# A change to a kernel

A Trainium2 kernel in raw Bass. Each change is traced through the code before it is run; then its result is given, and at the end why.

## The inputs

From the reference program:

~~~python
kernel_name = 'mk_prb_d2_jaxref_r4_60d1b3'
~~~

The reference program's inputs, by name, type and shape:

~~~text
L0_attn_x: float32 [2, 2048, 256]
L0_attn_W_z: float32 [256, 256]
L0_attn_W_params: float32 [96, 256]
L0_attn_conv_w: float32 [256, 1, 4]
L0_attn_W_dt: float32 [256, 64]
L0_attn_b_dt: float32 [256]
L0_attn_A_log: float32 [256, 16]
L0_attn_D: float32 [256]
L0_attn_W_out: float32 [256, 256]
L0_ffn_controller: float32 [256, 16, 4]
L0_ffn_f1: float32 [256, 16, 4, 64]
L0_ffn_f2: float32 [16, 4, 64, 256]
L0_ffn_bias: float32 [16, 4, 64]
L1_attn_fw_Win: float32 [256, 1024]
L1_attn_fw_convw: float32 [512, 4]
L1_attn_fw_convb: float32 [512]
L1_attn_fw_Wx: float32 [512, 48]
L1_attn_fw_Wdt: float32 [16, 512]
L1_attn_fw_bdt: float32 [512]
L1_attn_fw_Alog: float32 [512, 16]
L1_attn_fw_D: float32 [512]
L1_attn_fw_Wout: float32 [512, 256]
L1_attn_bw_Win: float32 [256, 1024]
L1_attn_bw_convw: float32 [512, 4]
L1_attn_bw_convb: float32 [512]
L1_attn_bw_Wx: float32 [512, 48]
L1_attn_bw_Wdt: float32 [16, 512]
L1_attn_bw_bdt: float32 [512]
L1_attn_bw_Alog: float32 [512, 16]
L1_attn_bw_D: float32 [512]
L1_attn_bw_Wout: float32 [512, 256]
L1_attn_fwn_w: float32 [256]
L1_attn_fwn_b: float32 [256]
L1_attn_fin_w: float32 [256]
L1_attn_fin_b: float32 [256]
L1_attn_ff_W1: float32 [256, 512]
L1_attn_ff_b1: float32 [512]
L1_attn_ff_W2: float32 [512, 256]
L1_attn_ff_b2: float32 [256]
L1_ffn_W_exp: float32 [256, 1024]
L1_ffn_b_exp: float32 [1024]
L1_ffn_up_weights: float32 [10, 512, 2, 2]
L1_ffn_up_bias: float32 [1024]
L1_ffn_down_weights: float32 [10, 512, 2, 2]
L1_ffn_W_con: float32 [1024, 256]
L1_ffn_b_con: float32 [256]
L1_ffn_down_bias: float32 [256]
~~~

## The kernel

This version passes the check below. Parts that the changes do not touch are left out, as marked.

~~~python
from contextlib import ExitStack
import concourse.bass as bass
from concourse import mybir
ALU = mybir.AluOpType
ACT = mybir.ActivationFunctionType
F32 = mybir.dt.float32
BF16 = mybir.dt.bfloat16
AX = mybir.AxisListType
P = 128
E = 256
C = E // P
B = 2
L = 2048
T = B * L
TT = 512
TC = 1024
NS = 16
KC = 4
PAD = KC - 1
# ... lines 20 to 23 left out
EPS = 1e-5
ds = bass.ds
class Mem:
    used = []
    def __init__(self, nc, ctx, tag):
        self.nc, self.ctx, self.tag = nc, ctx, tag
    def sb(self, name, shape, dt=F32):
        return self.ctx.enter_context(self.nc.sbuf_tensor(f"{self.tag}_{name}", shape, dt))
    def ps(self, name, shape, dt=F32):
        return self.ctx.enter_context(self.nc.psum_tensor(f"{self.tag}_{name}", shape, dt))
    def sem(self, name):
        Mem.used.append(self.nc.alloc_semaphore(name=f"{self.tag}_{name}"))
        return Mem.used[-1]
# ... lines 37 to 39 left out
    Mem.used = []
# ... lines 41 to 43 left out
        zeroed, step = m.sem("zeroed"), m.sem("step")
        block = ctx.enter_context(nc.Block())
        @block.vector
        def _(dve):
            dve.memset(k.mean[:], 1.0 / E)
            dve.memset(k.xn[:, :, :, 0:PAD], 0.0)
            dve.memset(k.xn[:, :, :, PAD + L:LP], 0.0).then_inc(zeroed, 1)
        @block.gpsimd
        def _(pool):
            pool.memset(k.ident[:], 0.0).then_inc(step, 1)
            pool.wait_ge(step, 1)
            pool.affine_select(out=k.ident[:], in_=k.ident[:], compare_op=ALU.not_equal, fill=1.0,
                               base=0, pattern=[[-1, P]], channel_multiplier=1).then_inc(step, 1)
# ... lines 57 to 62 left out
def layernorm(nc, k, src, load=None, save=None, before=None):
    with ExitStack() as ctx:
        m = Mem(nc, ctx, "ln" if load is not None else "ln1")
        stat, var = m.ps("mean", [P, 2, TT]), m.ps("var", [P, 2, TT])
        sq = m.sb("sq", [P, 2, C, TT])
        logv, r0, r2, ra, rstd = (m.sb(n, [P, 2, TT]) for n in ("logv", "r0", "r2", "ra", "rstd"))
        half_mean = m.sb("half_mean", [P, P])
        epst = m.sb("eps", [P, 1])
        PB = L // TT
        set_up, mean_ready, centred = m.sem("set_up"), m.sem("mean_ready"), m.sem("centred")
        squared, var_ready, root, root_ready = m.sem("squared"), m.sem("var_ready"), m.sem("root"), m.sem("root_ready")
        logged, newton, normed, saved = m.sem("logged"), m.sem("newton"), m.sem("normed"), m.sem("saved")
        loaded = [m.sem(f"loaded{q}") for q in range(PB)] if load is not None else None
        if before is not None:
            before.place(m)
        block = ctx.enter_context(nc.Block())
# ... lines 79 to 96 left out
        def _(sp):
            if load is not None:
                def body(b):
                    for q in range(PB):
                        sp.wait_ge(centred, b * (q + 2) + 1)
                        sp.dma_start(src[:, :, ds(b * L + q * TT, TT)],
                                     load.rearrange("(c p) t -> p c t", p=P)[:, :, ds(b * L + q * TT, TT)]
                                     ).then_inc(loaded[q], 16)
                over_batches(sp, body)
            if before is not None:
                def body(b):
                    for q in range(PB):
                        before.load(sp, b * PB + q, b * (PB // 2) + q // 2, q % 2)
                over_batches(sp, body)
        @block.gpsimd
        def _(pool):
            pool.sem_inc(normed, 2)
            def body(b):
                for q in range(PB):
                    i = b * PB + q
                    if save is not None:
                        pool.wait_ge(before.added, 2 + (i + 1))
                        pool.dma_start(save.rearrange("(c p) t -> p c t", p=P)[:, :, ds(b * L + q * TT, TT)],
                                       src[:, :, ds(b * L + q * TT, TT)]).then_inc(saved, 16)
                    pool.wait_ge(newton, 4 + 2 * i + 2)
                    for c in range(C):
                        xs = k.xn[:, c, b, ds(PAD + q * TT, TT)]
                        ins = pool.tensor_tensor(xs, xs, rstd[:, q % 2, :], ALU.mult)
                    ins.then_inc(normed, 1)
            over_batches(pool, body)
            if save is not None:
                pool.wait_ge(saved, 16 * B * PB)
# ... lines 129 to 189 left out
                def centre(q):
                    i = b * PB + q
                    dve.wait_ge(mean_ready, i + 1)
                    for c in range(C):
                        ins = dve.scalar_tensor_tensor(
                            out=k.xn[:, c, b, ds(PAD + q * TT, TT)], in0=src[:, c, ds(b * L + q * TT, TT)], scalar=-0.5,
                            in1=stat[:, q % 2, :], op0=ALU.mult, op1=ALU.add)
                    ins.then_inc(centred, 1)
# ... lines 198 to 213 left out
        banks = m.ps("banks", [P, 8, TT])
        self.banks = banks
# ... lines 216 to 263 left out
        ea, neg_a, mask, keep = (m.sb(n, [P, C * NS]) for n in ("ea", "neg_a", "mask", "keep"))
        den, rec, reff, rsum = (m.sb(n, [P, C * NS]) for n in ("den", "rec", "reff", "rsum"))
        rsum_t = m.sb("rsum_t", [NS, C, P])
        one = m.sb("one", [P, 1])
# ... lines 268 to 278 left out
        banks = r.banks
# ... lines 280 to 298 left out
        block = ctx.enter_context(nc.Block())
        def part(x, g, first=0):
# ... lines 301 to 645 left out
def experts0(nc, k, acc):
    GS, SL, F = 16, 64, 64
# ... lines 648 to 650 left out
    EG = 8
    NE = SL // EG
    KEPT = 4
# ... lines 654 to 656 left out
        perm_t = Mem(nc, keep, "exp").sb("perm_t", [P, T])
# ... lines 658 to 671 left out
            banks = m.ps("banks", [P, 8, TT])
# ... lines 673 to 681 left out
            def _(sp):
                ctl = a["controller"].rearrange("(c p) m -> p c m", p=P)
                for dst, src in ((ctrl[:, :, 0:SL], ctl), (ctrl[:, :, SL:P], ctl), (bias[:], a["bias"]),
                                 (tie[:], a["tie"])):
                    sp.dma_start(dst, src).then_inc(loaded, 16)
                first = a["f1"].rearrange("(c p) (e s) f -> p c e s f", p=P, s=EG)
                second = a["f2"].rearrange("(e q two) f d -> (two f) e q d", e=NE, two=2)
                for n in range(B * NE):
                    e, j = n % NE, n % 2
                    if n >= 2:
                        sp.wait_ge(in_ready, n - 1)
                    sp.dma_start(f1[:, j], first[:, :, e]).then_inc(f1_loaded[j], 16)
                    if n >= 2:
                        sp.wait_ge(fill_ready, 2 * (n - 1))
                    sp.dma_start(f2[:, j], second[:, e]).then_inc(f2_loaded[j], 16)
            @block.gpsimd
            def _(pool):
                for n in range(B * NE):
                    b, e = n // NE, n % NE
                    for h in range(2):
                        r = (2 * n + h) % KEPT
                        pool.wait_ge(act_kept, 2 * n + h + 1)
                        pool.wait_ge(dve_kept, 2 * n + h + 1)
                        pool.dma_start(z[b, :, e * EG + h * 4:e * EG + h * 4 + 4, :], inter[:, r]).then_inc(stored[r], 16)
                for r in range(KEPT):
                    pool.wait_ge(stored[r], 16 * (2 * B * NE // KEPT))
# ... lines 708 to 788 left out
                def relu(n):
                    j = n % 2
                    dve.wait_ge(in_ready, n + 1)
                    if n >= 2:
                        dve.wait_ge(fill_ready, 2 * (n - 1))
                    at = n % NE * (EG // 2)
                    dve.tensor_tensor(inner[:, j], hidden[j].rearrange("p (s g) -> p s g", g=P),
                                      bias[:, at:at + EG // 2].unsqueeze(2).broadcast_to([P, EG // 2, P]),
                                      ALU.add).then_inc(biased, 1)
                    dve.wait_ge(biased, n + 1)
                    dve.tensor_scalar(inner[:, j], inner[:, j], 0.0, None, ALU.max).then_inc(inner_ready, 1)
# ... lines 800 to 914 left out
        self.acc, self.perm_t, self.z, self.ident = acc, perm_t, z, ident
# ... lines 916 to 981 left out
def mixer1(nc, k):
# ... lines 983 to 987 left out
    SLOTS, HR = 4, 3
# ... lines 989 to 1014 left out
    with ExitStack() as ctx:
# ... lines 1016 to 1021 left out
        centre = m.sb("centre", [P, 2, P])
        wsum = m.sb("wsum", [P, MB])
        one, eps, zero = m.sb("one", [P, 1]), m.sb("eps", [P, 1]), m.sb("zero", [P, PAD])
# ... lines 1025 to 1036 left out
        res, sq = m.sb("res", [P, 2, C, TT]), m.sb("sq", [P, C, TT])
        yf = lin.rearrange("p (c t) -> p c t", c=C)
        logv, r0 = (m.sb(n, [P, TT]) for n in ("logv", "r0"))
        mid = sq[0:32, 0, :].bitcast(BF16)
        banks = m.ps("banks", [P, 8, TT])
# ... lines 1042 to 1055 left out
        stored, yf_loaded = [m.sem(f"stored{j}") for j in range(2)], m.sem("yf_loaded")
        LOADS = 19 * 16
        block = ctx.enter_context(nc.Block())
# ... lines 1059 to 1160 left out
        def _(pool):
            def times_u(p, g, hf):
                pool.wait_ge(soft_done, p * MB + g + 1)
                pool.wait_ge(u_ready, p * MB + g + 1)
                ins = pool.tensor_tensor(half(dtu[:, g, :], hf), half(dt[:, g, :], hf), half(u[:, p % 2, g, :], hf), ALU.mult)
# ... lines 1166 to 1175 left out
            def drives(un, hf):
# ... lines 1177 to 1182 left out
                ins = pool.tensor_tensor(half(side_in[:, 2, :], hf), half(spread[:, i % SLOTS, :], hf),
# ... lines 1184 to 1203 left out
        def _(act):
            def save_state(un):
# ... lines 1206 to 1209 left out
                last = h[:, un % HR, 0:1] if way(p) else h[:, un % HR, TC - 1:TC]
                act.activation(state[:, at:at + 1], last, ACT.Copy)
            def decays(un):
# ... lines 1213 to 1217 left out
                act.activation(drive[un % 2] if pooled(un) else side_in[:, un % 2, :], dt[:, at // NS, :], ACT.Exp,
                               scale=neg_a[:, way(p), at:at + 1]).then_inc(decay_ready, 1)
            def keep_xi(p, g, hf):
                base = 0 if way(p) else PAD
# ... lines 1222 to 1236 left out
            def first_tap(p, g):
                j, key = g % 2, ("xi", p, g, 1)
                act.wait_ge(free[steps.bank(*key)], steps.full(*key))
                if p >= 2:
                    last = ("out", p - 2, 1, 1)
                    act.wait_ge(full[steps.bank(*last)], steps.full(*last))
                x0 = PAD if way(p) else 0
                act.activation(u[:, p % 2, g, :], x[:, j, x0:x0 + TC], ACT.Identity, bias=small[:, way(p), 0, g:g + 1],
                               scale=taps[:, way(p), g, 0:1]).then_inc(tap0, 1)
# ... lines 1246 to 1281 left out
            def soft_in(p, g):
# ... lines 1283 to 1287 left out
                bias = small[:, way(p), 1, g:g + 1]
# ... lines 1289 to 1394 left out
        def _(dve):
            def centre_wout(count):
# ... lines 1397 to 1400 left out
                for g in range(MB):
                    ins = dve.tensor_scalar(wout[:, g, :], wout[:, g, :], wsum[:, g:g + 1], None, ALU.add)
# ... lines 1403 to 1412 left out
            def rest_of(p, hf):
# ... lines 1414 to 1417 left out
                dve.tensor_tensor(half(rest, hf), side_bank(*key)[0:32, :], half(parts[0:32, p % 2, :], hf),
                                  ALU.subtract).then_inc(free[steps.bank(*key)], 1)
            def less_mid(p):
                dve.wait_ge(mid_ready, p + 1)
                dve.tensor_tensor(rest, rest, mid, ALU.subtract).then_inc(rest_less, 1)
            def soft(p, g, part):
                i = p * MB + g
                if part == 0:
                    dve.wait_ge(one_more, i + 1)
                    dve.scalar_tensor_tensor(out=dt[:, g, :], in0=dt[:, g, :], scalar=-1.0, in1=ex, op0=ALU.add,
                                             op1=ALU.subtract).then_inc(soft_step, 1)
                if part == 1:
                    dve.wait_ge(log_done, i + 1)
                    dve.wait_ge(soft_step, 2 * i + 1)
                    dve.tensor_tensor(dtu[:, g, :], dtu[:, g, :], dt[:, g, :], ALU.subtract).then_inc(soft_step, 1)
# ... lines 1433 to 1442 left out
            def near_root(p, hf):
                i, key = 2 * p + hf, ("var", p, hf)
                dve.wait_ge(root_ready, i + 1)
                dve.scalar_tensor_tensor(out=logv[:], in0=side_bank(*key), scalar=EPS, in1=logv[:], op0=ALU.add,
                                         op1=ALU.mult).then_inc(free[steps.bank(*key)], 1)
            def root_of(p, hf):
                key = ("var", p, hf)
                dve.wait_ge(free[steps.bank(*key)], steps.full(*key))
                dve.scalar_tensor_tensor(out=logv[:], in0=logv[:], scalar=-3.0, in1=r0[:], op0=ALU.add,
                                         op1=ALU.mult).then_inc(newton, 1)
            def normed(p, hf, c):
                i = 2 * p + hf
                dve.wait_ge(newton, i + 1)
                dve.wait_ge(res_kept, 2 * i + c + 1)
                ins = dve.scalar_tensor_tensor(out=res[:, hf, c, :], in0=res[:, hf, c, :], scalar=norm_s[:, 0, c:c + 1],
                                               in1=logv[:], op0=ALU.mult, op1=ALU.mult)
                if way(p):
                    ins.then_inc(scaled, 1)
                elif c == C - 1:
                    ins.then_inc(y_out, 1)
            def joined(p, hf, c):
# ... lines 1464 to 1466 left out
                dve.wait_ge(scaled, 2 * i + c + 1)
                dve.wait_ge(yf_loaded, 16 * (i + 1))
                ins = dve.scalar_tensor_tensor(out=res[:, hf, c, :], in0=res[:, hf, c, :], scalar=norm_s[:, 1, c:c + 1],
                                               in1=yf[:, c, :], op0=ALU.add, op1=ALU.add)
                if c == C - 1:
                    ins.then_inc(y_out, 1)
# ... lines 1473 to 1513 left out
            dve.wait_ge(loaded, LOADS)
# ... lines 1515 to 1528 left out
            def scans(un):
# ... lines 1530 to 1539 left out
                step = slice(None, None, -1) if way(p) else slice(None)
# ... lines 1541 to 1550 left out
        def _(pe):
# ... lines 1552 to 1587 left out
            def project(p, c, hf, part):
                bank = into("out", p, c, hf) if part == 0 else side_bank("out", p, c, hf)
                if part == 0:
                    pe.wait_ge(gated, (p + 1) * MB)
                    pe.wait_ge(wout_ready, way(p) + 1)
# ... lines 1593 to 1650 left out
            pe.wait_ge(loaded, LOADS)
            pe.wait_ge(setup, 1)
            for hf in range(2):
                mm = pe.matmul(y_bank[:, hf, :], k.ident[:], win[:, 0, 0:TT], start=True, stop=True)
            mm.then_inc(y_opened, 1)
            for p in range(-1, NP + 1):
                for s in slots(p):
                    un = unit_no(p, 0, s)
                    if un == 0:
                        spread_b(0)
                    if 0 <= un and un + 1 < NU and not pooled(un + 1):
                        spread_b(un + 1)
                    late = un % NS == 2
                    if 2 <= un < NU + 2 and not late:
                        add(un - 2)
                    side(p, s)
                    if 2 <= un < NU + 2 and late:
                        add(un - 2)
H = 1024
# ... lines 1670 to 1722 stand in the diff
                    ins = dve.tensor_copy(swap[:, n, :].rearrange("p (a two s) -> p a two s", two=2, s=s)[:, :, side, :],
# ... lines 1724 to 1963 stand in the diff
    Mem.used = []
    with ExitStack() as ctx:
        m = Mem(nc, ctx, "kept")
        k = Kept()
        k.ident = m.sb("ident", [P, P])
        k.mean = m.sb("mean", [P, P])
        k.sel = m.sb("sel", [96, NS, P], BF16)
        k.xn = m.sb("xn", [P, C, B, LP])
        k.a = a
        k.x1 = nc.dram_tensor("x1_scratch", (E, T), F32, kind="Internal").ap()
        k.yf, k.y = (nc.dram_tensor(n, (E, L + T), F32, kind="Internal").ap() for n in ("fw_scratch", "both_scratch"))
        constants(nc, k)
        with ExitStack() as first:
            acc = Mem(nc, first, "first").sb("acc", [P, C, T])
# ... lines 1978 to 1982 left out
        last(nc, k, out)
def _factors(w, upward):
    import numpy as np
    i = np.arange(H)
    own, cross = [], []
    for stage in range(LANE + ACROSS):
# ... lines 1989 to 1993 left out
        cross.append(leaves if (stage < LANE) == upward else arrives)
    order = list(range(LANE + ACROSS)) if upward else list(range(LANE + ACROSS))[::-1]
    return [np.stack([v[n].reshape(HB, P).T for n in order], axis=1) for v in (own, cross)]
def _laid_out(i):
# ... lines 1998 to 2000 left out
    def cols(name):
        return arr(name).reshape(-1, P).T
    a = {"xT": arr("L0_attn_x").transpose(2, 0, 1).reshape(E, T),
# ... lines 2004 to 2009 left out
    for way in ("fw", "bw"):
# ... lines 2011 to 2036 left out
~~~

## The check

Each version is built for the chip and then run in the instruction-level simulator with its race detector on. The run must end, and the outputs must be finite and agree with the reference within bounds. A version can fail by a data race, a semaphore race, a deadlock, NaN or inf, wrong values, a read of memory that it has not written, or a refusal by the build. The simulator fills memory that was never written with NaN and refuses most reads of bytes that still belong to an earlier tile. The race detector takes semaphore waits and drains, with what follows from them, as order. Queue order serves between TensorE's matmuls and transposes, except in the row-tile case below; on another engine it does not order a compute instruction's write after an earlier compute instruction's read, whatever the distance. It also counts as data races, when nothing orders them, two engines on one PSUM bank and 32-partition quadrant, reads included; two matmuls from different row tiles of one tiling mode into one bank and quadrant; and two Pool instructions in which different Q7 cores both read or both write the same 16 partitions, the cores being counted from each operand's start partition. A wait on an engine's compute instruction covers its earlier compute instructions. Most reads of SBUF or PSUM bytes last written under another tensor's name are refused, padding included.

## Change 1, to the kernel above

~~~diff
--- before.py
+++ after.py
@@ -1670,53 +1670,194 @@
 HB = H // P
 LANE = 7
 ACROSS = 3
-def butterflies(nc, k, up, down, spare, fac, loads):
+def last(nc, k, out):
+    FF = 512
+    FB = FF // P
+    NT = T // TT
+    W = E + 1
+    SLOT_STEPS = (0, 12, 11, 11, 11, 11, 0, 0)
+    a = k.a
     with ExitStack() as ctx:
-        m = Mem(nc, ctx, "fly")
+        m = Mem(nc, ctx, "fin")
+        up, down, spare = (m.sb(n, [P, HB, W]) for n in ("up", "down", "spare"))
+        fac = m.sb("fac", [P, 4, LANE + ACROSS, HB])
         swap, mat = m.sb("swap", [P, LANE, P]), m.sb("mat", [P, 4, P])
-        banks = m.ps("banks", [P, 4, TT])
-        swapped, half, mat_ready = m.sem("swapped"), m.sem("half"), m.sem("mat_ready")
-        turned, kept = m.sem("turned"), m.sem("kept")
-        scaled, crossed, ready = ([m.sem(f"{n}{w}") for w in range(2)] for n in ("scaled", "crossed", "ready"))
-        width = up.shape[2]
-        filled = m.sem("filled")
-        loaded = [m.sem(f"loaded{n}") for n in range(3)]
+        up_b, w_up = m.sb("up_b", [P, HB]), m.sb("w_up", [P, C, H])
+        w1, w2, b1 = m.sb("w1", [P, C, FF]), m.sb("w2", [P, FB, E]), m.sb("b1", [P, FB])
+        vec, add_b = m.sb("vec", [P, 5, C]), m.sb("add_b", [P, C])
+        y, x1 = m.sb("y", [P, 2, C, TT]), m.sb("x1", [P, 2, C, TT])
+        f, g, sq = m.sb("f", [P, FB, TT]), m.sb("g", [P, HB, TT]), m.sb("sq", [P, C, TT])
+        base = m.sb("base", [P, NT, C, TT])
+        logv, r0, ra, rstd = (m.sb(n, [P, TT]) for n in ("logv", "r0", "ra", "rstd"))
+        eps = m.sb("eps", [P, 1])
+        banks = m.ps("banks", [P, 8, TT])
+        (fac_loaded, down_loaded, up_loaded, w1_loaded, w2_loaded, filled, swapped, half, mat_ready, turned, kept, w_turned,
+         w_ready, biased, f_ready, f_kept, ff_ready, summed, mean_ready, centred, squared, var_ready, logged, root_ready,
+         newton, finished, up_ready, g_ready, down_ready, o_ready) = (m.sem(n) for n in (
+             "fac_loaded down_loaded up_loaded w1_loaded w2_loaded filled swapped half mat_ready turned kept w_turned "
+             "w_ready biased f_ready f_kept ff_ready summed mean_ready centred squared var_ready logged root_ready "
+             "newton finished up_ready g_ready down_ready o_ready").split())
+        scaled, crossed = ([m.sem(f"{n}{w}") for w in range(2)] for n in ("scaled", "crossed"))
+        y_loaded, x1_loaded = ([m.sem(f"{n}{j}") for j in range(2)] for n in ("y_loaded", "x1_loaded"))
+        stored = m.sem("stored")
         block = ctx.enter_context(nc.Block())
         way = [(up, 0, LANE, 0), (down, ACROSS, 0, 2)]
+        lane_steps = [(n, j) for n in range(LANE) for j in range(HB)]
+        begun = [sum(SLOT_STEPS[:i]) for i in range(NT + 1)]
         def buffers(w, n):
             return (way[w][0], spare) if n % 2 == 0 else (spare, way[w][0])
-        def across_act(act, w):
-            for n in range(ACROSS):
-                a, b = buffers(w, n)
-                if n:
-                    act.wait_ge(crossed[w], n * HB)
-                for j in range(HB):
-                    act.activation(b[:, j, :], a[:, j, :], ACT.Copy,
-                                   scale=fac[:, way[w][3], way[w][2] + n, j:j + 1]).then_inc(scaled[w], 1)
-        def across_dve(dve, w):
-            for n in range(ACROSS):
-                a, b = buffers(w, n)
-                stride = 1 << (n if w == 0 else ACROSS - 1 - n)
-                if n:
-                    dve.wait_ge(crossed[w], n * HB)
-                for j in range(HB):
-                    dve.wait_ge(scaled[w], n * HB + j + 1)
-                    dve.scalar_tensor_tensor(out=b[:, j, :], in0=a[:, j ^ stride, :],
-                                             scalar=fac[:, way[w][3] + 1, way[w][2] + n, j:j + 1], in1=b[:, j, :],
-                                             op0=ALU.mult, op1=ALU.add).then_inc(crossed[w], 1)
-            dve.wait_ge(crossed[w], ACROSS * HB)
-            dve.tensor_copy(way[w][0][:], spare[:]).then_inc(ready[w], 1)
+        def token_tile(ap, i, shift):
+            return ap.rearrange("(c p) t -> p c t", p=P)[:, :, shift + i * TT:shift + (i + 1) * TT]
         @block.sync
         def _(sp):
+            def load_y(i):
+                if i >= 2:
+                    sp.wait_ge(summed, i - 1)
+                sp.dma_start(y[:, i % 2], token_tile(k.y, i, L)).then_inc(y_loaded[i % 2], 16)
+            def load_x1(i):
+                if i >= 2:
+                    sp.wait_ge(finished, i - 1)
+                sp.dma_start(x1[:, i % 2], token_tile(k.x1, i, 0)).then_inc(x1_loaded[i % 2], 16)
             sp.wait_ge(filled, 1)
-            for group, signal in zip(loads, loaded):
-                for dst, src in group:
-                    sp.dma_start(dst, src).then_inc(signal, 16)
-            for group, signal in zip(loads, loaded):
-                sp.wait_ge(signal, 16 * len(group))
+            sp.dma_start(w1[:], a["W1"].rearrange("(c p) m -> p c m", p=P)).then_inc(w1_loaded, 16)
+            load_y(0)
+            for dst, src in ((b1[:], a["b1"]), (vec[:], a["vec"]), (up_b[:], a["up_bias"])):
+                sp.dma_start(dst, src).then_inc(w1_loaded, 16)
+            sp.dma_start(fac[:], a["factors"]).then_inc(fac_loaded, 16)
+            sp.dma_start(down[:, :, 0:E], a["W_con"].rearrange("(j p) e -> p j e", p=P)).then_inc(down_loaded, 16)
+            sp.dma_start(w2[:], a["W2"].rearrange("(c p) m -> p c m", p=P)).then_inc(w2_loaded, 16)
+            load_y(1)
+            sp.dma_start(up[:], a["exp"].rearrange("(j p) e -> p j e", p=P)).then_inc(up_loaded, 16)
+            load_x1(0)
+            load_x1(1)
+            for i in range(2, NT):
+                load_y(i)
+                load_x1(i)
+            for i in range(NT):
+                sp.wait_ge(o_ready, i + 1)
+                sp.dma_start(token_tile(out, i, 0), base[:, i]).then_inc(stored, 16)
+            sp.wait_ge(stored, 16 * NT)
+        @block.scalar
+        def _(act):
+            def across(w):
+                for n in range(ACROSS):
+                    src, dst = buffers(w, n)
+                    if n:
+                        act.wait_ge(crossed[w], n * HB)
+                    for j in range(HB):
+                        act.activation(dst[:, j, :], src[:, j, :], ACT.Copy,
+                                       scale=fac[:, way[w][3], way[w][2] + n, j:j + 1]).then_inc(scaled[w], 1)
+            def lanes(i):
+                for s in range(begun[i], begun[i + 1]):
+                    j = lane_steps[s][1]
+                    for w in range(2):
+                        act.wait_ge(turned, 2 * s + w + 1)
+                        act.activation(way[w][0][:, j, :], banks[:, w, 0:W], ACT.Copy).then_inc(kept, 1)
+            def relu(i, h):
+                act.wait_ge(f_ready, FB * i + h + 1)
+                if i:
+                    act.wait_ge(ff_ready, i)
+                act.activation(f[:, h, :], banks[:, 2 + h % 2, :], ACT.Relu, bias=b1[:, h:h + 1]).then_inc(f_kept, 1)
+            def square(i):
+                act.wait_ge(centred, i + 1)
+                if i:
+                    act.wait_ge(var_ready, i)
+                act.activation(sq[:], base[:, i], ACT.Square).then_inc(squared, 1)
+            def root(i):
+                act.wait_ge(var_ready, i + 1)
+                if i:
+                    act.wait_ge(finished, i)
+                act.activation(logv[:], banks[:, 7, :], ACT.Ln, bias=eps[:, 0:1]).then_inc(logged, 1)
+                act.wait_ge(logged, i + 1)
+                act.activation(r0[:], logv[:], ACT.Exp, scale=-0.5).then_inc(root_ready, 1)
+            act.preload_act_table_set("natural_log_exp_and_others")
+            act.wait_ge(w1_loaded, 64)
+            act.wait_ge(filled, 1)
+            for i in range(NT):
+                if i == NT - 1:
+                    across(0)
+                for h in range(FB):
+                    relu(i, h)
+                if i == 0:
+                    act.wait_ge(fac_loaded, 16)
+                    act.wait_ge(down_loaded, 16)
+                    across(1)
+                if i:
+                    square(i - 1)
+                lanes(i)
+                if i:
+                    root(i - 1)
+            square(NT - 1)
+            root(NT - 1)
+            for i in range(NT):
+                for h in range(HB):
+                    act.wait_ge(up_ready, i * HB + h + 1)
+                    if i == 0 and h == 0:
+                        act.wait_ge(biased, 2)
+                    act.activation(g[:, h, :], banks[:, h % 4, :], ACT.Gelu, bias=up_b[:, h:h + 1]).then_inc(g_ready, 1)
         @block.vector
         def _(dve):
-            dve.memset(down[:, :, E:width], 0.0).then_inc(filled, 1)
+            def across(w):
+                for n in range(ACROSS):
+                    src, dst = buffers(w, n)
+                    stride = 1 << (n if w == 0 else ACROSS - 1 - n)
+                    if n:
+                        dve.wait_ge(crossed[w], n * HB)
+                    for j in range(HB):
+                        dve.wait_ge(scaled[w], n * HB + j + 1)
+                        dve.scalar_tensor_tensor(out=dst[:, j, :], in0=src[:, j ^ stride, :],
+                                                 scalar=fac[:, way[w][3] + 1, way[w][2] + n, j:j + 1], in1=dst[:, j, :],
+                                                 op0=ALU.mult, op1=ALU.add).then_inc(crossed[w], 1)
+            def lanes(first, end):
+                for s in range(first, end):
+                    n, j = lane_steps[s]
+                    for w in range(2):
+                        if s >= 2:
+                            dve.wait_ge(turned, 2 * (s - 2) + w + 1)
+                        dve.tensor_scalar(mat[:, (2 * s + w) % 4, :], k.ident[:],
+                                          fac[:, way[w][3], n + way[w][1], j:j + 1], None, ALU.mult).then_inc(half, 1)
+                    for w in range(2):
+                        one = mat[:, (2 * s + w) % 4, :]
+                        dve.wait_ge(half, 2 * s + w + 1)
+                        dve.scalar_tensor_tensor(out=one, in0=swap[:, n if w == 0 else LANE - 1 - n, :],
+                                                 scalar=fac[:, way[w][3] + 1, n + way[w][1], j:j + 1], in1=one,
+                                                 op0=ALU.mult, op1=ALU.add).then_inc(mat_ready, 1)
+            def residual(i):
+                dve.wait_ge(ff_ready, i + 1)
+                dve.wait_ge(y_loaded[i % 2], 16 * (i // 2 + 1))
+                for c in range(C):
+                    ins = dve.scalar_tensor_tensor(out=base[:, i, c, :], in0=banks[:, 4 + c, :], scalar=vec[:, 0, c:c + 1],
+                                                   in1=y[:, i % 2, c, :], op0=ALU.add, op1=ALU.add)
+                ins.then_inc(summed, 1)
+            def centre(i):
+                dve.wait_ge(mean_ready, i + 1)
+                dve.wait_ge(summed, i + 1)
+                for c in range(C):
+                    ins = dve.tensor_tensor(base[:, i, c, :], base[:, i, c, :], banks[:, 6, :], ALU.subtract)
+                ins.then_inc(centred, 1)
+            def finish(i):
+                dve.wait_ge(root_ready, i + 1)
+                dve.scalar_tensor_tensor(out=ra[:], in0=banks[:, 7, :], scalar=EPS, in1=r0[:], op0=ALU.add,
+                                         op1=ALU.mult).then_inc(newton, 1)
+                dve.wait_ge(newton, 5 * i + 1)
+                dve.scalar_tensor_tensor(out=ra[:], in0=ra[:], scalar=-0.5, in1=r0[:], op0=ALU.mult,
+                                         op1=ALU.mult).then_inc(newton, 1)
+                dve.wait_ge(newton, 5 * i + 2)
+                dve.scalar_tensor_tensor(out=rstd[:], in0=ra[:], scalar=1.5, in1=r0[:], op0=ALU.add,
+                                         op1=ALU.mult).then_inc(newton, 1)
+                dve.wait_ge(newton, 5 * i + 3)
+                dve.wait_ge(squared, i + 1)
+                dve.wait_ge(x1_loaded[i % 2], 16 * (i // 2 + 1))
+                for c in range(C):
+                    dve.scalar_tensor_tensor(out=base[:, i, c, :], in0=base[:, i, c, :], scalar=vec[:, 1, c:c + 1],
+                                             in1=rstd[:], op0=ALU.mult, op1=ALU.mult).then_inc(newton, 1)
+                for c in range(C):
+                    dve.wait_ge(newton, 5 * i + 4 + c)
+                    ins = dve.scalar_tensor_tensor(out=base[:, i, c, :], in0=base[:, i, c, :], scalar=add_b[:, c:c + 1],
+                                                   in1=x1[:, i % 2, c, :], op0=ALU.add, op1=ALU.add)
+                ins.then_inc(finished, 1)
+            dve.memset(eps[:], EPS)
+            dve.memset(down[:, :, E:W], 0.0).then_inc(filled, 1)
             for n in range(LANE):
                 s = 1 << n
                 for side in range(2):
@@ -1724,240 +1865,147 @@
                                           k.ident[:].rearrange("p (a two s) -> p a two s", two=2, s=s)[:, :, 1 - side, :])
             ins.then_inc(swapped, 1)
             dve.wait_ge(filled, 1)
-            dve.wait_ge(loaded[0], 16 * len(loads[0]))
-            across_dve(dve, 1)
+            dve.wait_ge(w1_loaded, 64)
+            dve.tensor_tensor(add_b[:], vec[:, 2, :], vec[:, 3, :], ALU.add).then_inc(biased, 1)
+            dve.wait_ge(biased, 1)
+            dve.tensor_tensor(add_b[:], add_b[:], vec[:, 4, :], ALU.add)
+            dve.wait_ge(fac_loaded, 16)
+            dve.wait_ge(down_loaded, 16)
+            across(1)
             dve.wait_ge(swapped, 1)
-            with dve.Fori(0, LANE) as n:
-                for j in range(HB):
-                    i = n * (2 * HB) + 2 * j
-                    for w in range(2):
-                        dve.wait_ge(turned, i + w + 1)
-                        dve.tensor_scalar(mat[:, (2 * j + w) % 4, :], k.ident[:], fac[:, way[w][3], ds(n + way[w][1], 1), j],
-                                          None, ALU.mult).then_inc(half, 1)
-                    for w in range(2):
-                        one = mat[:, (2 * j + w) % 4, :]
-                        sw = n if w == 0 else n * -1 + (LANE - 1)
-                        dve.wait_ge(half, i + w + 1)
-                        dve.scalar_tensor_tensor(out=one, in0=swap[:, ds(sw, 1), :].rearrange("p n q -> p (n q)"),
-                                                 scalar=fac[:, way[w][3] + 1, ds(n + way[w][1], 1), j], in1=one,
-                                                 op0=ALU.mult, op1=ALU.add).then_inc(mat_ready, 1)
-            across_dve(dve, 0)
+            for i in range(NT):
+                first, end = begun[i], begun[i + 1]
+                third = (end - first) // 3
+                lanes(first, first + third)
+                if i >= 2:
+                    finish(i - 2)
+                lanes(first + third, first + 2 * third)
+                if i:
+                    centre(i - 1)
+                lanes(first + 2 * third, end)
+                residual(i)
+                if i == NT - 2:
+                    across(0)
+            dve.wait_ge(crossed[0], ACROSS * HB)
+            dve.tensor_tensor(up_b[:], up_b[:], spare[:, :, E:W].rearrange("p j o -> p (j o)"), ALU.add).then_inc(biased, 1)
+            for n in range(HB * C):
+                dve.wait_ge(w_turned, n + 1)
+                dve.tensor_copy(w_up[:, n % C, n // C * P:(n // C + 1) * P], banks[:, n % 2, 0:P]).then_inc(w_ready, 1)
+                if n == 3:
+                    finish(NT - 2)
+                if n == 7:
+                    centre(NT - 1)
+            finish(NT - 1)
+            for i in range(NT):
+                dve.wait_ge(down_ready, i + 1)
+                dve.wait_ge(finished, i + 1)
+                for c in range(C):
+                    ins = dve.tensor_tensor(base[:, i, c, :], banks[:, 4 + 2 * (i % 2) + c, :], base[:, i, c, :], ALU.add)
+                ins.then_inc(o_ready, 1)
         @block.tensor
         def _(pe):
-            pe.sem_inc(turned, 4)
-            pe.wait_ge(ready[1], 1)
-            pe.wait_ge(loaded[1], 16 * len(loads[1]))
-            with pe.Fori(0, LANE) as n:
-                for j in range(HB):
+            def hidden(i, h):
+                n = FB * i + h
+                if h == 0:
+                    pe.wait_ge(y_loaded[i % 2], 16 * (i // 2 + 1))
+                if n >= 2:
+                    pe.wait_ge(f_kept, n - 1)
+                for c in range(C):
+                    mm = pe.matmul(banks[:, 2 + h % 2, :], w1[:, c, h * P:(h + 1) * P], y[:, i % 2, c, :],
+                                   start=c == 0, stop=c == C - 1)
+                mm.then_inc(f_ready, 1)
+            def feed(i, c):
+                pe.wait_ge(f_kept, FB * (i + 1))
+                if i == 0:
+                    pe.wait_ge(w2_loaded, 16)
+                if i:
+                    pe.wait_ge(summed, i)
+                for h in range(FB):
+                    mm = pe.matmul(banks[:, 4 + c, :], w2[:, h, c * P:(c + 1) * P], f[:, h, :], start=h == 0, stop=h == FB - 1)
+                if c == C - 1:
+                    mm.then_inc(ff_ready, 1)
+            def mean(i):
+                pe.wait_ge(summed, i + 1)
+                if i:
+                    pe.wait_ge(centred, i)
+                for c in range(C):
+                    mm = pe.matmul(banks[:, 6, :], k.mean[:], base[:, i, c, :], start=c == 0, stop=c == C - 1)
+                mm.then_inc(mean_ready, 1)
+            def variance(i):
+                pe.wait_ge(squared, i + 1)
+                if i:
+                    pe.wait_ge(finished, i)
+                for c in range(C):
+                    mm = pe.matmul(banks[:, 7, :], k.mean[:], sq[:, c, :], start=c == 0, stop=c == C - 1)
+                mm.then_inc(var_ready, 1)
+            def lanes(first, end):
+                for s in range(first, end):
+                    n, j = lane_steps[s]
                     for w in range(2):
-                        i = n * (2 * HB) + (2 * j + w)
-                        slot = (2 * j + w) % 4
-                        pe.wait_ge(mat_ready, i + 1)
-                        pe.wait_ge(kept, i + 1)
-                        pe.matmul(banks[:, slot, 0:width], mat[:, slot, :], way[w][0][:, j, :], start=True,
+                        if s == 0:
+                            pe.wait_ge(up_loaded, 16)
+                            pe.wait_ge(crossed[1], ACROSS * HB)
+                        pe.wait_ge(mat_ready, 2 * s + w + 1)
+                        if s:
+                            pe.wait_ge(kept, 2 * (s - 1) + w + 1)
+                        src = spare if w and n == 0 else way[w][0]
+                        pe.matmul(banks[:, w, 0:W], mat[:, (2 * s + w) % 4, :], src[:, j, :], start=True,
                                   stop=True).then_inc(turned, 1)
-        @block.scalar
-        def _(act):
-            act.sem_inc(kept, 4)
-            act.wait_ge(filled, 1)
-            act.wait_ge(loaded[0], 16 * len(loads[0]))
-            across_act(act, 1)
-            with act.Fori(0, LANE) as n:
-                for j in range(HB):
-                    for w in range(2):
-                        i = n * (2 * HB) + (2 * j + w)
-                        act.wait_ge(turned, 4 + (i + 1))
-                        act.activation(way[w][0][:, j, :], banks[:, (2 * j + w) % 4, 0:width], ACT.Copy).then_inc(kept, 1)
-            act.wait_ge(kept, 4 + 2 * LANE * HB)
-            act.wait_ge(ready[1], 1)
-            across_act(act, 0)
-def last(nc, k, out):
-    FF = 512
-    FB = FF // P
-    a = k.a
-    W = E + 1
-    with ExitStack() as keep:
-        mk = Mem(nc, keep, "fin")
-        up, down = mk.sb("up", [P, HB, W]), mk.sb("down", [P, HB, W])
-        up_b, w_up = mk.sb("up_b", [P, HB]), mk.sb("w_up", [P, C, H])
-        w1, w2, b1 = mk.sb("w1", [P, C, FF]), mk.sb("w2", [P, FB, E]), mk.sb("b1", [P, FB])
-        vec = mk.sb("vec", [P, 5, C])
-        add_b = mk.sb("add_b", [P, C])
-        with ExitStack() as ctx:
-            m = Mem(nc, ctx, "fina")
-            spare = m.sb("spare", [P, HB, W])
-            fac = m.sb("fac", [P, 4, LANE + ACROSS, HB])
-            butterflies(nc, k, up, down, spare, fac, [
-                [(fac[:], a["factors"]), (down[:, :, 0:E], a["W_con"].rearrange("(j p) e -> p j e", p=P))],
-                [(up[:], a["exp"].rearrange("(j p) e -> p j e", p=P))],
-                [(up_b[:], a["up_bias"]), (w1[:], a["W1"].rearrange("(c p) m -> p c m", p=P)),
-                 (w2[:], a["W2"].rearrange("(c p) m -> p c m", p=P)), (b1[:], a["b1"]), (vec[:], a["vec"])]])
-        with ExitStack() as ctx:
-            m = Mem(nc, ctx, "finb")
-            y, x1 = m.sb("y", [P, 2, C, TT]), m.sb("x1", [P, 2, C, TT])
-            f, g = m.sb("f", [P, FB, TT]), m.sb("g", [P, HB, TT])
-            res, sq, o = m.sb("res", [P, C, TT]), m.sb("sq", [P, C, TT]), m.sb("o", [P, 2, C, TT])
-            logv, r0, ra, rb, rstd = (m.sb(n, [P, TT]) for n in ("logv", "r0", "ra", "rb", "rstd"))
-            eps = m.sb("eps", [P, 1])
-            banks = m.ps("banks", [P, 8, TT])
-            (turned, w_ready, f_ready, f_kept, ff_ready, summed, up_ready, g_ready, mean_ready, centred, squared, var_ready,
-             logged, root_ready, newton, step, down_ready, o_ready) = (m.sem(n) for n in (
-                 "turned w_ready f_ready f_kept ff_ready summed up_ready g_ready mean_ready centred squared var_ready "
-                 "logged root_ready newton step down_ready o_ready").split())
-            loaded = [m.sem(f"loaded{j}") for j in range(2)]
-            stored = [m.sem(f"stored{j}") for j in range(2)]
-            slot_free = m.sem("slot_free")
-            NT = T // TT
-            STEPS = 8
-            block = ctx.enter_context(nc.Block())
-            @block.sync
-            def _(sp):
-                yd, xd, od = (v.rearrange("(c p) t -> p c t", p=P) for v in (k.y, k.x1, out))
-                with sp.Fori(0, NT // 2) as i2:
-                    for j in range(2):
-                        i = i2 * 2 + j
-                        sp.wait_ge(o_ready, i + 1)
-                        sp.dma_start(y[:, j], yd[:, :, ds(i * TT + L, TT)]).then_inc(loaded[j], 16)
-                        sp.dma_start(x1[:, j], xd[:, :, ds(i * TT, TT)]).then_inc(loaded[j], 16)
-            @block.gpsimd
-            def _(pool):
-                od = out.rearrange("(c p) t -> p c t", p=P)
-                pool.sem_inc(slot_free, 1)
-                with pool.Fori(0, NT // 2) as i2:
-                    for j in range(2):
-                        i = i2 * 2 + j
-                        pool.wait_ge(o_ready, 2 + (i + 1))
-                        pool.dma_start(od[:, :, ds(i * TT, TT)], o[:, j]).then_inc(stored[j], 16)
-                        pool.wait_ge(stored[j], i2 * 16 + 16)
-                        pool.sem_inc(slot_free, 1)
-            @block.tensor
-            def _(pe):
-                for j in range(HB):
-                    for c in range(C):
-                        n = j * C + c
-                        if n >= 4:
-                            pe.wait_ge(w_ready, n - 3)
-                        pe.transpose(banks[:, n % 4, 0:P], up[:, j, c * P:(c + 1) * P], k.ident[:]).then_inc(turned, 1)
-                pe.wait_ge(w_ready, HB * C)
-                with pe.Fori(0, NT // 2) as i2:
-                    for j in range(2):
-                        i = i2 * 2 + j
-                        pe.wait_ge(loaded[j], i2 * 32 + 32)
-                        pe.wait_ge(o_ready, 2 + i)
-                        for h in range(FB):
-                            for c in range(C):
-                                mm = pe.matmul(banks[:, h, :], w1[:, c, h * P:(h + 1) * P], y[:, j, c, :],
-                                               start=c == 0, stop=c == C - 1)
-                            mm.then_inc(f_ready, 1)
-                        for h in range(FB):
-                            pe.wait_ge(f_kept, i * FB + (h + 1))
-                        for c in range(C):
-                            for h in range(FB):
-                                mm = pe.matmul(banks[:, 6 + c, :], w2[:, h, c * P:(c + 1) * P], f[:, h, :],
-                                               start=h == 0, stop=h == FB - 1)
-                        mm.then_inc(ff_ready, 1)
-                        def up_block(h):
-                            if h >= 4:
-                                pe.wait_ge(g_ready, i * HB + (h - 3))
-                            for c in range(C):
-                                mm = pe.matmul(banks[:, h % 4, :], w_up[:, c, h * P:(h + 1) * P],
-                                               xnow(c, i2, j), start=c == 0, stop=c == C - 1)
-                            mm.then_inc(up_ready, 1)
-                        def xnow(c, i2, j):
-                            return k.xn[:, c, :, :].rearrange("p b t -> p (b t)")[
-                                :, ds(i2 * (2 * TT) + (i2 // 2) * (2 * PAD) + (j * TT + PAD), TT)]
-                        for h in range(4):
-                            up_block(h)
-                        pe.wait_ge(summed, i + 1)
-                        for c in range(C):
-                            mm = pe.matmul(banks[:, 6, :], k.mean[:], res[:, c, :], start=c == 0, stop=c == C - 1)
-                        mm.then_inc(mean_ready, 1)
-                        for h in range(4, HB):
-                            up_block(h)
-                        pe.wait_ge(squared, i + 1)
-                        for c in range(C):
-                            mm = pe.matmul(banks[:, 7, :], k.mean[:], sq[:, c, :], start=c == 0, stop=c == C - 1)
-                        mm.then_inc(var_ready, 1)
-                        for h in range(HB):
-                            pe.wait_ge(g_ready, i * HB + (h + 1))
-                            for c in range(C):
-                                mm = pe.matmul(banks[:, 4 + c, :], down[:, h, c * P:(c + 1) * P], g[:, h, :],
-                                               start=h == 0, stop=h == HB - 1)
-                        mm.then_inc(down_ready, 1)
-            @block.scalar
-            def _(act):
-                act.wait_ge(w_ready, HB * C)
-                with act.Fori(0, NT) as i:
-                    for h in range(FB):
-                        act.wait_ge(f_ready, i * FB + (h + 1))
-                        act.activation(f[:, h, :], banks[:, h, :], ACT.Relu, bias=b1[:, h:h + 1]).then_inc(f_kept, 1)
-                    def gelu(h):
-                        act.wait_ge(up_ready, i * HB + (h + 1))
-                        act.activation(g[:, h, :], banks[:, h % 4, :], ACT.Gelu, bias=up_b[:, h:h + 1]).then_inc(g_ready, 1)
-                    for h in range(4):
-                        gelu(h)
-                    act.wait_ge(centred, i + 1)
-                    act.activation(sq[:], res[:], ACT.Square).then_inc(squared, 1)
-                    for h in range(4, HB):
-                        gelu(h)
-                    act.preload_act_table_set("natural_log_exp_and_others")
-                    act.wait_ge(var_ready, i + 1)
-                    act.activation(logv[:], banks[:, 7, :], ACT.Ln, bias=eps[:, 0:1]).then_inc(logged, 1)
-                    act.wait_ge(logged, i + 1)
-                    act.activation(r0[:], logv[:], ACT.Exp, scale=-0.5).then_inc(root_ready, 1)
-            @block.vector
-            def _(dve):
-                dve.memset(eps[:], EPS)
-                for j in range(HB):
-                    for c in range(C):
-                        n = j * C + c
-                        dve.wait_ge(turned, n + 1)
-                        dve.tensor_copy(w_up[:, c, j * P:(j + 1) * P], banks[:, n % 4, 0:P]).then_inc(w_ready, 1)
-                dve.tensor_tensor(up_b[:], up_b[:], up[:, :, E:W].rearrange("p j o -> p (j o)"), ALU.add)
-                dve.tensor_tensor(add_b[:], vec[:, 3, :], vec[:, 4, :], ALU.add).then_inc(o_ready, 2)
-                dve.wait_ge(o_ready, 2)
-                with dve.Fori(0, NT // 2) as i2:
-                    for j in range(2):
-                        i = i2 * 2 + j
-                        dve.wait_ge(ff_ready, i + 1)
-                        dve.wait_ge(loaded[j], i2 * 32 + 32)
-                        for c in range(C):
-                            ins = dve.scalar_tensor_tensor(out=res[:, c, :], in0=banks[:, 6 + c, :], scalar=vec[:, 0, c:c + 1],
-                                                           in1=y[:, j, c, :], op0=ALU.add, op1=ALU.add)
-                        ins.then_inc(summed, 1)
-                        dve.wait_ge(summed, i + 1)
-                        dve.wait_ge(mean_ready, i + 1)
-                        for c in range(C):
-                            ins = dve.tensor_tensor(res[:, c, :], res[:, c, :], banks[:, 6, :], ALU.subtract)
-                        ins.then_inc(centred, 1)
-                        dve.wait_ge(root_ready, i + 1)
-                        dve.scalar_tensor_tensor(out=ra[:], in0=banks[:, 7, :], scalar=EPS, in1=r0[:], op0=ALU.add,
-                                                 op1=ALU.mult).then_inc(newton, 1)
-                        dve.wait_ge(newton, i * 3 + 1)
-                        dve.scalar_tensor_tensor(out=rb[:], in0=ra[:], scalar=-0.5, in1=r0[:], op0=ALU.mult,
-                                                 op1=ALU.mult).then_inc(newton, 1)
-                        dve.wait_ge(newton, i * 3 + 2)
-                        dve.scalar_tensor_tensor(out=rstd[:], in0=rb[:], scalar=1.5, in1=r0[:], op0=ALU.add,
-                                                 op1=ALU.mult).then_inc(newton, 1)
-                        dve.wait_ge(newton, i * 3 + 3)
-                        for c in range(C):
-                            dve.tensor_tensor(res[:, c, :], res[:, c, :], rstd[:], ALU.mult).then_inc(step, 1)
-                        for c in range(C):
-                            dve.wait_ge(step, i * STEPS + (c + 1))
-                            dve.tensor_scalar(res[:, c, :], res[:, c, :], vec[:, 1, c:c + 1], vec[:, 2, c:c + 1],
-                                              ALU.mult, ALU.add).then_inc(step, 1)
-                        for c in range(C):
-                            dve.wait_ge(step, i * STEPS + (3 + c))
-                            dve.tensor_tensor(res[:, c, :], res[:, c, :], x1[:, j, c, :], ALU.add).then_inc(step, 1)
-                        dve.wait_ge(down_ready, i + 1)
-                        dve.wait_ge(slot_free, i + 1)
-                        for c in range(C):
-                            dve.wait_ge(step, i * STEPS + (5 + c))
-                            ins = dve.scalar_tensor_tensor(out=o[:, j, c, :], in0=banks[:, 4 + c, :], scalar=add_b[:, c:c + 1],
-                                                           in1=res[:, c, :], op0=ALU.add, op1=ALU.add)
-                            ins.then_inc(step, 1)
-                        dve.wait_ge(step, i * STEPS + 8)
-                        dve.memset(eps[:], EPS).then_inc(o_ready, 1)
+            def upward(i, h):
+                b, at = i * TT // L, PAD + i * TT % L
+                n = i * HB + h
+                if n >= 4:
+                    pe.wait_ge(g_ready, n - 3)
+                for c in range(C):
+                    mm = pe.matmul(banks[:, h % 4, :], w_up[:, c, h * P:(h + 1) * P], k.xn[:, c, b, at:at + TT],
+                                   start=c == 0, stop=c == C - 1)
+                mm.then_inc(up_ready, 1)
+            def downward(i, h):
+                pe.wait_ge(g_ready, i * HB + h + 1)
+                if i >= 2 and h == 0:
+                    pe.wait_ge(o_ready, i - 1)
+                for c in range(C):
+                    mm = pe.matmul(banks[:, 4 + 2 * (i % 2) + c, :], down[:, h, c * P:(c + 1) * P], g[:, h, :],
+                                   start=h == 0, stop=h == HB - 1)
+                return mm
+            pe.wait_ge(w1_loaded, 64)
+            for i in range(NT):
+                first, n = begun[i], SLOT_STEPS[i]
+                at = [first + n * q // 8 for q in range(9)]
+                for h in range(FB):
+                    hidden(i, h)
+                    lanes(at[h], at[h + 1])
+                if i:
+                    mean(i - 1)
+                lanes(at[4], at[5])
+                for c in range(C):
+                    feed(i, c)
+                    lanes(at[5 + c], at[6 + c])
+                if i:
+                    variance(i - 1)
+                lanes(at[7], at[8])
+            pe.wait_ge(crossed[0], ACROSS * HB)
+            for n in range(HB * C):
+                if n >= 2:
+                    pe.wait_ge(w_ready, n - 1)
+                else:
+                    pe.wait_ge(kept, 2 * len(lane_steps))
+                pe.transpose(banks[:, n % 2, 0:P], spare[:, n // C, n % C * P:(n % C + 1) * P], k.ident[:]).then_inc(w_turned, 1)
+                if n == 6:
+                    mean(NT - 1)
+            variance(NT - 1)
+            pe.wait_ge(w_ready, HB * C)
+            for i in range(NT):
+                if i == 0:
+                    pe.wait_ge(f_kept, FB * NT)
+                    pe.wait_ge(summed, NT)
+                if i == 1:
+                    pe.wait_ge(finished, NT)
+                for h in range(HB):
+                    upward(i, h)
+                for h in range(HB):
+                    mm = downward(i, h)
+                mm.then_inc(down_ready, 1)
 class Kept:
     pass
 def program(nc, a, out):
~~~

### Trace

1. Hunk by hunk.
   - Hunk 1, `butterflies` removed, `last` rewritten: one set of tensors (`up`, `down`, `spare`, `fac`, `swap`, `mat`, `base` and others), one PSUM tensor `banks` [P, 8, TT], and about thirty semaphores. `SLOT_STEPS = (0, 12, 11, 11, 11, 11, 0, 0)` spreads the lane steps over token tiles.
   - Hunk 1, SP: loads of weights, `y`, `x1`, and the final stores of `base`.
   - Hunk 1, Act: `across`, `lanes`, `relu`, `square`, `root`, then gelu.
   - Hunk 1 and hunk 2, DVE: `across`, `lanes`, `residual`, `centre`, `finish`, and the `w_up` copies.
   - Hunk 2, PE: `hidden`, `feed`, `mean`, `variance`, `lanes`, then transposes, `upward`, `downward`. Banks: 0-1 lanes, 2-3 hidden, 4-5 feed, 6 mean, 7 variance.

2. Space. In bytes per partition: `up`/`down`/`spare` 3·8·257·4 = 24672, `base` 32768, `g` 16384, `y`, `x1`, `f` and `w_up` 8192 each, the four [P, TT] tensors 8192, and the rest about 19300. That is about 134 KB. The kept tensors (`xn` about 33 KB, `sel` 4 KB, `ident`, `mean`) add about 38 KB. The Trainium skill's SBUF page gives about 208 KiB usable, so this fits. `banks` takes all 8 PSUM banks and no more.

3. Loads. `w1_loaded` receives four DMAs of 16 and every waiter asks for 64, so no partial count is trusted. `y_loaded[j]` and `x1_loaded[j]` are per slot: `load_y(2)` waits `summed >= 1`, which follows `residual(0)`'s own wait on `y_loaded[0]`, so two loads of one slot are never in flight together. The matmuls of `hidden(0)` on `y` precede `ff_ready`, which `residual(0)` waits on. `load_x1(2)` waits `finished >= 1`; `finish(0)` sits in DVE slot 2 and does not need `load_y(3)`. These close.

4. Initial contents. `dve.memset(eps[:], EPS)` precedes the memset that carries `filled`, and Act waits `filled >= 1`, which covers it. Columns E:W of `down` are zeroed while columns 0:E are loaded, so the bytes do not overlap. `across(1)` reads `fac` and `down` after `fac_loaded` and `down_loaded` on both engines. Its buffers go down→spare, spare→down, down→spare, so the result lies in `spare`. PE picks `spare if w and n == 0`, which agrees.

5. Slot 0, i = 0. `begun` = [0, 0, 12, 23, 34, 45, 56, 56, 56], so slot 0 has no lane steps. PE issues `hidden(0, 0..3)`: for n = 2 it waits `f_kept >= 1`, for n = 3 `f_kept >= 2`. Act runs `relu(0, 0..3)`, giving `f_kept` = 4 and consuming `f_ready` 1 to 4. `feed(0, 0)` and `feed(0, 1)` wait `f_kept >= 4` and raise `ff_ready` to 1. Act and DVE then run `across(1)` against each other, `scaled[1]` and `crossed[1]` reaching 24. DVE's `lanes(0, 0)` is empty, and `residual(0)` raises `summed` to 1. Slot 0 finishes.

6. Slot 1 on PE, i = 1. `first` = 0, n = 12, and `at = [first + n * q // 8 ...]` gives 0, 1, 3, 4, 6, 7, 9, 10, 12. The order is `hidden(1, 0)`, lanes step 0, `hidden(1, 1)`, lanes steps 1 and 2, `hidden(1, 2)`, lanes step 3, `hidden(1, 3)`, lanes steps 4 and 5, then `mean(0)`.

7. Slot 1 on Act. The order in the loop is `for h in range(FB): relu(i, h)`, then `square(i - 1)`, then `lanes(i)`. The question: can PE's lane steps proceed while Act is still among its relus? PE's step s has
   `if s: pe.wait_ge(kept, 2 * (s - 1) + w + 1)`
   and `kept` is raised only by `act.activation(way[w][0][:, j, :], banks[:, w, 0:W], ACT.Copy).then_inc(kept, 1)` inside Act's `lanes`. The former `act.sem_inc(kept, 4)` is gone with `butterflies`.

8. By hand. `hidden(1, 0)` has n = 4 and waits `f_kept >= 3`, which holds; `f_ready` becomes 5. Step 0 has no `kept` wait, only `up_loaded`, `crossed[1] >= 24` and `mat_ready >= 1` then 2; DVE supplies `mat` for steps 0 and 1 without waiting for `turned`, so step 0 issues and `turned` becomes 2. `hidden(1, 1)` has n = 5 and waits `f_kept >= 4`, already met; `f_ready` becomes 6. Step 1, w = 0: `kept >= 1` is demanded, and `kept` is 0.

9. Act meanwhile: `relu(1, 0)` waits `f_ready >= 5`, met, and `ff_ready >= 1`, met. `relu(1, 1)` waits `f_ready >= 6`, met. `relu(1, 2)` waits `f_ready >= FB * 1 + 2 + 1 = 7`. The seventh increment comes from `hidden(1, 2)`, which stands behind lane steps 1 and 2 on PE. Act's queue is strict FIFO by the TensorE page of the Trainium skill, and its lane copies stand behind `relu(1, 3)`. So PE waits for `kept` from Act, and Act waits for `f_ready` from PE. Neither moves.

10. Could anyone else release it? DVE raises neither `kept` nor `f_ready`; it makes step 2's and 3's `mat` only once `turned` covers steps 0 and 1, and stops. SP waits on `finished`. No other printed line adds to either count. TensorE may pull a weight load ahead, but the skill says MATMULs stay in program order, and a blocked semaphore wait holds the later ones. The cycle depends on no timing.

11. A second knot on the same pattern, even without the relus: `square(0)` waits `centred >= 1`, that needs `mean(0)`, and `mean(0)` stands behind lane steps 0 to 5, of which steps 1 to 5 need `kept` from copies placed after `square(0)`. This repeats in slots 2 to 5, where n = 11 gives at[4] = first + 5.

12. The remaining places, briefly. Banks 4 and 5 are guarded by `summed`, bank 6 by `centred`, bank 7 by `finished`, and `f` by `ff_ready`. `mat`'s four slots are guarded by `turned` of step s - 2. The operands read are legal for their engines: DVE's two-tensor ops take at most one input from PSUM. No access ahead of slot 1's stop stands out as unordered.

13. Weighing. Space and early loads close, and no race was found before the stop. The cycle of steps 8 and 9 is met on every schedule, in slot 1 with `f_ready` at 6 and `kept` at 0. The run is expected not to end.

Verdict before the run: it deadlocks (chance of passing: 3 in 100).

### Result

The version deadlocked.

~~~text
DeadlockException: Deadlock detected!
simulate(): machine quiescent with 21 timeline(s) still parked — deadlock:
  core 0 I-20838: parked on SemWait { wait: SyncWait { sync_type: semaphore, id: 180, ant_name: Some("fin_finished"), wait_mode: sem_ge_imm, wait_value: Some(1), wait_reg: None }, receive_overhead_ns: 0 }
  core 0 I-20924: parked on SemWait { wait: SyncWait { sync_type: semaphore, id: 169, ant_name: Some("fin_f_ready"), wait_mode: sem_ge_imm, wait_value: Some(7), wait_reg: None }, receive_overhead_ns: 4 }
  core 0 I-21543: parked on SemWait { wait: SyncWait { sync_type: semaphore, id: 164, ant_name: Some("fin_turned"), wait_mode: sem_ge_imm, wait_value: Some(3), wait_reg: None }, receive_overhead_ns: 7 }
[cut]
~~~

## Trying a fix

Step 9 found this: Act is parked on fin_f_ready 7 in relu(1, 2), with hidden(1, 2) held behind PE's kept wait. fin_turned 3 is DVE's step 3, fin_finished 1 is SP's load_x1(2); the rest is cut. Act must copy lanes between relus, and before square (step 11).

~~~diff
--- before.py
+++ after.py
@@ -1748,6 +1748,6 @@
                         act.activation(dst[:, j, :], src[:, j, :], ACT.Copy,
                                        scale=fac[:, way[w][3], way[w][2] + n, j:j + 1]).then_inc(scaled[w], 1)
-            def lanes(i):
-                for s in range(begun[i], begun[i + 1]):
+            def lanes(first, end):
+                for s in range(first, end):
                     j = lane_steps[s][1]
                     for w in range(2):
@@ -1777,6 +1777,8 @@
                 if i == NT - 1:
                     across(0)
+                at = [begun[i] + SLOT_STEPS[i] * q // 8 for q in range(9)]
                 for h in range(FB):
                     relu(i, h)
+                    lanes(at[h], at[h + 1])
                 if i == 0:
                     act.wait_ge(fac_loaded, 16)
@@ -1785,5 +1787,5 @@
                 if i:
                     square(i - 1)
-                lanes(i)
+                lanes(at[4], at[8])
                 if i:
                     root(i - 1)
~~~

Act now follows PE's order. Before square(i - 1) it has copied every step ahead of mean(i - 1), and DVE's centre needs turned only to step first + 5 or first + 3, so both knots open. The remaining lanes reach PE's variance with squared raised. Counts and space are unchanged. Slots 6 and 7 have no lane steps. The risk is a race or wrong value in the long tail that the deadlock hid; none was found on reading. Chance of passing: 85 in 100.

The patched version passed the check.

The run confirms both openings together: relus sliced with lane copies, and steps 0 to 5 copied before `square(0)`. Neither was tested alone, and the patched version was not run on a chip. It cures the fault by reordering Act's queue, adds no wait and takes back no line of the change's plan. As before the patch, `root(i - 1)` stays behind the last lane copies; in slots 1 to 5 the last of these wait for matmuls that PE issues after `variance(i - 1)`.

## Why change 1 failed

The rule comes from the code: each queue is in order, so a wait must not sit, on its own engine, ahead of an increment that its release depends on. Before the change the lane steps had a block of their own in `butterflies`, where PE and Act walked the same `n`, `j`, `w` loops, and the relus stood in a later block. The Trainium skill keeps MATMULs in program order and Act FIFO, so a chip would hang as well (not run).

The trace in hindsight. Right verdict and right cause. Steps 7 to 9 decided it, and they hold. Step 1's "about thirty semaphores" is an undercount: the list names 30, and `scaled`, `crossed`, `y_loaded`, `x1_loaded` and `stored` bring the total to 39. Step 10 is loose on DVE: with `turned` at 2 it can make step 2's `mat`, and it stops at step 3, whose first wait is for 3. Step 11's knot is in the code too, though the failing run stopped before reaching it; the patched version lacks it. Step 2 holds, since the version was built and simulated. The failing run reached the closures of steps 3, 4 and 12 only in part; the patched version ran through all of them and passed, which bears them out for that order of Act's queue.

To carry over. When one engine's work is split into slices between other tasks, check that the engine which frees its banks reaches each freeing increment without first waiting for work that stands behind it on the first engine: follow the first slice whose wait needs the other's increment. The two orders need not be the same.
